# First version of a fused RWKV-6 block (layer norms, token shift, WKV scan, group norm, channel mix) in raw Bass, software-pipelined over eight chunks on five engines with hand-placed semaphores

A Trainium2 kernel in raw Bass, reviewed for correctness before it was run.

## The reference

~~~python
import numpy as np
import jax
import jax.numpy as jnp
def _softmax(x, axis=-1):
    return jax.nn.softmax(x, axis=axis)
def _gelu(x):
    return jax.nn.gelu(x, approximate=True)
def _silu(x):
    return jax.nn.silu(x)
def _sigmoid(x):
    return jax.nn.sigmoid(x)
def _layernorm(x, axis=-1, eps=1e-05):
    m = jnp.mean(x, axis=axis, keepdims=True)
    v = jnp.var(x, axis=axis, keepdims=True)
    return (x - m) / jnp.sqrt(v + eps)
def _scatter_add(tgt, idx, src, axis=0):
    return tgt.at[idx].add(src)
def _segment_sum(src, seg, n):
    return jax.ops.segment_sum(src, seg, n)
kernel_name = 'mk_xattn_seq_d1_seqx_r8_1d617c'
def setup_inputs(seed: int=0):
    np.random.seed(seed)
    _w = jnp.asarray
    def _rec_inputs():
        import jax
        import jax.numpy as jnp
        _rk = jax.random.key(seed)
        x = -0.0002928 + 1 * jax.random.normal(jax.random.fold_in(_rk, 1), (64, 64, 256), jnp.float32)
        _lenS = 64 - jax.random.randint(jax.random.fold_in(_rk, 7), (64,), 0, max(1, 64 // 4) + 1, jnp.int32)
        _lenS2 = 64 - jax.random.randint(jax.random.fold_in(_rk, 8), (64,), 0, max(1, 64 // 4) + 1, jnp.int32)
        _ctx_2048P = jax.random.normal(jax.random.fold_in(_rk, 11), (64, 16, 256), jnp.float32)
        _ctx_2048c = jax.random.dirichlet(jax.random.fold_in(_rk, 511), 0.3 * jnp.ones((16,), jnp.float32), (64, 64))
        _ctx_2048t = jnp.einsum('bsk,bkd->bsd', _ctx_2048c, _ctx_2048P)
        _ctx_2048t = _ctx_2048t * jax.lax.rsqrt(jnp.mean(jnp.square(_ctx_2048t)) + 1e-12) * 0.953939
        ctx_2048 = 0.000189249 + 0.0999589 * (_ctx_2048t + 0.3 * jax.random.normal(jax.random.fold_in(_rk, 611), (64, 64, 256), jnp.float32))
        return (x, ctx_2048)
    x, ctx_2048 = _rec_inputs()
    def _L0_xattn_setup():
        import jax, jax.numpy as jnp
        import numpy as np
        B, L, E, H = (4, 64, 256, 32)
        S = E // H
        EXTRA_MAA, EXTRA_DECAY = (32, 64)
        EPS = 1e-05
        def _ln(x, w, b):
            m = jnp.mean(x, axis=-1, keepdims=True)
            v = jnp.mean((x - m) ** 2, axis=-1, keepdims=True)
            return (x - m) * jax.lax.rsqrt(v + EPS) * w + b
        def _token_shift(xn, prev_row):
            first = (prev_row - xn[:, 0])[:, None]
            rest = xn[:, :-1] - xn[:, 1:]
            return jnp.concatenate([first, rest], axis=1)
        key = jax.random.key(seed)
        ks = jax.random.split(key, 24)
        rn = lambda k, shp, s=1.0: jax.random.normal(k, shp, dtype=jnp.float32) * s
        return dict(x=rn(ks[0], (B, L, E)), state=rn(ks[1], (B, 2 + S, E), 0.1), ln1_w=jnp.ones((E,), jnp.float32), ln1_b=jnp.zeros((E,), jnp.float32), ln2_w=jnp.ones((E,), jnp.float32), ln2_b=jnp.zeros((E,), jnp.float32), maa_x=rn(ks[2], (E,), 0.02), maa_w1=rn(ks[3], (E, 5 * EXTRA_MAA), 0.02), maa_w2=rn(ks[4], (5, EXTRA_MAA, E), 0.02), maa_stack=rn(ks[5], (5, E), 0.02), time_decay=rn(ks[6], (E,), 0.5), decay_w1=rn(ks[7], (E, EXTRA_DECAY), 0.02), decay_w2=rn(ks[8], (EXTRA_DECAY, E), 0.02), faaaa=rn(ks[9], (H, S), 0.1), Wr=rn(ks[10], (E, E), 0.02), Wk=rn(ks[11], (E, E), 0.02), Wv=rn(ks[12], (E, E), 0.02), Wg=rn(ks[13], (E, E), 0.02), Wo=rn(ks[14], (E, E), 0.02), gn_w=jnp.ones((E,), jnp.float32), gn_b=jnp.zeros((E,), jnp.float32), ffn_maa_k=rn(ks[15], (E,), 0.02), ffn_maa_r=rn(ks[16], (E,), 0.02), ffn_Wk=rn(ks[17], (E, E), 0.02), ffn_Wr=rn(ks[18], (E, E), 0.02), ffn_Wv=rn(ks[19], (E, E), 0.02), i=0)
    _L0_xattn_all = _L0_xattn_setup()
    _L0_xattn_in = {k: v for k, v in _L0_xattn_all.items() if k in ('ln1_w', 'ln1_b', 'ln2_w', 'ln2_b', 'maa_x', 'maa_w1', 'maa_w2', 'maa_stack', 'time_decay', 'decay_w1', 'decay_w2', 'faaaa', 'Wr', 'Wk', 'Wv', 'Wg', 'Wo', 'gn_w', 'gn_b', 'ffn_maa_k', 'ffn_maa_r', 'ffn_Wk', 'ffn_Wr', 'ffn_Wv')}
    del _L0_xattn_all
    return {'x': x, 'ctx_2048': ctx_2048, 'L0_xattn_ln1_w': _L0_xattn_in['ln1_w'], 'L0_xattn_ln1_b': _L0_xattn_in['ln1_b'], 'L0_xattn_ln2_w': _L0_xattn_in['ln2_w'], 'L0_xattn_ln2_b': _L0_xattn_in['ln2_b'], 'L0_xattn_maa_x': _L0_xattn_in['maa_x'], 'L0_xattn_maa_w1': _L0_xattn_in['maa_w1'], 'L0_xattn_maa_w2': _L0_xattn_in['maa_w2'], 'L0_xattn_maa_stack': _L0_xattn_in['maa_stack'], 'L0_xattn_time_decay': _L0_xattn_in['time_decay'], 'L0_xattn_decay_w1': _L0_xattn_in['decay_w1'], 'L0_xattn_decay_w2': _L0_xattn_in['decay_w2'], 'L0_xattn_faaaa': _L0_xattn_in['faaaa'], 'L0_xattn_Wr': _L0_xattn_in['Wr'], 'L0_xattn_Wk': _L0_xattn_in['Wk'], 'L0_xattn_Wv': _L0_xattn_in['Wv'], 'L0_xattn_Wg': _L0_xattn_in['Wg'], 'L0_xattn_Wo': _L0_xattn_in['Wo'], 'L0_xattn_gn_w': _L0_xattn_in['gn_w'], 'L0_xattn_gn_b': _L0_xattn_in['gn_b'], 'L0_xattn_ffn_maa_k': _L0_xattn_in['ffn_maa_k'], 'L0_xattn_ffn_maa_r': _L0_xattn_in['ffn_maa_r'], 'L0_xattn_ffn_Wk': _L0_xattn_in['ffn_Wk'], 'L0_xattn_ffn_Wr': _L0_xattn_in['ffn_Wr'], 'L0_xattn_ffn_Wv': _L0_xattn_in['ffn_Wv']}
def reference(x, ctx_2048, L0_xattn_ln1_w, L0_xattn_ln1_b, L0_xattn_ln2_w, L0_xattn_ln2_b, L0_xattn_maa_x, L0_xattn_maa_w1, L0_xattn_maa_w2, L0_xattn_maa_stack, L0_xattn_time_decay, L0_xattn_decay_w1, L0_xattn_decay_w2, L0_xattn_faaaa, L0_xattn_Wr, L0_xattn_Wk, L0_xattn_Wv, L0_xattn_Wg, L0_xattn_Wo, L0_xattn_gn_w, L0_xattn_gn_b, L0_xattn_ffn_maa_k, L0_xattn_ffn_maa_r, L0_xattn_ffn_Wk, L0_xattn_ffn_Wr, L0_xattn_ffn_Wv):
    import jax
    import jax.numpy as jnp
    def _L0_xattn_ref(x, state, ln1_w, ln1_b, ln2_w, ln2_b, maa_x, maa_w1, maa_w2, maa_stack, time_decay, decay_w1, decay_w2, faaaa, Wr, Wk, Wv, Wg, Wo, gn_w, gn_b, ffn_maa_k, ffn_maa_r, ffn_Wk, ffn_Wr, ffn_Wv, i):
        import jax, jax.numpy as jnp
        import numpy as np
        B, L, E, H = (4, 64, 256, 32)
        S = E // H
        EXTRA_MAA, EXTRA_DECAY = (32, 64)
        EPS = 1e-05
        def _ln(x, w, b):
            m = jnp.mean(x, axis=-1, keepdims=True)
            v = jnp.mean((x - m) ** 2, axis=-1, keepdims=True)
            return (x - m) * jax.lax.rsqrt(v + EPS) * w + b
        def _token_shift(xn, prev_row):
            first = (prev_row - xn[:, 0])[:, None]
            rest = xn[:, :-1] - xn[:, 1:]
            return jnp.concatenate([first, rest], axis=1)
        b, l = (x.shape[0], x.shape[1])
        i0 = (2 + S) * i + 0
        i1 = (2 + S) * i + 1
        xn = _ln(x, ln1_w, ln1_b)
        sx = _token_shift(xn, state[:, i1])
        xxx = jnp.tanh((xn + sx * maa_x) @ maa_w1).reshape(b, l, 5, 1, EXTRA_MAA)
        xxx = jnp.matmul(xxx, maa_w2).reshape(b, l, 5, E)
        x5 = xn[:, :, None] + sx[:, :, None] * (maa_stack + xxx)
        w = jnp.exp(-jnp.exp(time_decay + jnp.tanh(x5[:, :, 1] @ decay_w1) @ decay_w2))
        w = w.reshape(b, l, H, S)
        r = (x5[:, :, 3] @ Wr.T).reshape(b, l, H, S)
        k = (x5[:, :, 0] @ Wk.T).reshape(b, l, H, S)
        v = (x5[:, :, 2] @ Wv.T).reshape(b, l, H, S)
        g = jax.nn.silu(x5[:, :, 4] @ Wg.T)
        s0 = state[:, (2 + S) * i + 2:(2 + S) * (i + 1)].reshape(b, H, S, S)
        u = faaaa[None, :, :, None]
        def step(s, rkvw):
            r_t, k_t, v_t, w_t = rkvw
            a = k_t[:, :, :, None] * v_t[:, :, None, :]
            out = jnp.einsum('bhk,bhkd->bhd', r_t, u * a + s)
            return (a + w_t[:, :, :, None] * s, out)
        xs = tuple((jnp.moveaxis(t, 1, 0) for t in (r, k, v, w)))
        _, outs = jax.lax.scan(step, s0, xs)
        att = jnp.moveaxis(outs, 0, 1).reshape(b, l, E)
        a4 = att.reshape(b, l, H, S)
        m = jnp.mean(a4, axis=-1, keepdims=True)
        var = jnp.mean((a4 - m) ** 2, axis=-1, keepdims=True)
        att = ((a4 - m) * jax.lax.rsqrt(var + EPS)).reshape(b, l, E) * gn_w + gn_b
        x = x + att * g @ Wo.T
        xn2 = _ln(x, ln2_w, ln2_b)
        sx2 = _token_shift(xn2, state[:, i0])
        xk = xn2 + sx2 * ffn_maa_k
        xr = xn2 + sx2 * ffn_maa_r
        rr = jax.nn.sigmoid(xr @ ffn_Wr.T)
        kk = jnp.square(jax.nn.relu(xk @ ffn_Wk.T))
        x = x + rr * (kk @ ffn_Wv.T)
        return x
    x = _L0_xattn_ref(x, ctx_2048, L0_xattn_ln1_w, L0_xattn_ln1_b, L0_xattn_ln2_w, L0_xattn_ln2_b, L0_xattn_maa_x, L0_xattn_maa_w1, L0_xattn_maa_w2, L0_xattn_maa_stack, L0_xattn_time_decay, L0_xattn_decay_w1, L0_xattn_decay_w2, L0_xattn_faaaa, L0_xattn_Wr, L0_xattn_Wk, L0_xattn_Wv, L0_xattn_Wg, L0_xattn_Wo, L0_xattn_gn_w, L0_xattn_gn_b, L0_xattn_ffn_maa_k, L0_xattn_ffn_maa_r, L0_xattn_ffn_Wk, L0_xattn_ffn_Wr, L0_xattn_ffn_Wv, 0)
    return x
_drawn_inputs = setup_inputs
def setup_inputs(seed=0):
    import zlib
    import numpy as np
    out = dict(_drawn_inputs(seed))
    spreads = {'L0_xattn_ln1_w': (1.0, 0.561),
     'L0_xattn_ln1_b': (0.0, 0.562),
     'L0_xattn_ln2_w': (1.0, 0.6),
     'L0_xattn_ln2_b': (0.0, 0.8),
     'L0_xattn_gn_w': (1.0, 0.6),
     'L0_xattn_gn_b': (0.0, 0.8)}
    factors = {'ctx_2048': 6.391,
     'L0_xattn_maa_x': 8.0,
     'L0_xattn_maa_w1': 6.979,
     'L0_xattn_maa_w2': 6.961,
     'L0_xattn_maa_stack': 8.0,
     'L0_xattn_time_decay': 2.778,
     'L0_xattn_decay_w1': 8.0,
     'L0_xattn_decay_w2': 8.0,
     'L0_xattn_faaaa': 5.393,
     'L0_xattn_ffn_maa_k': 8.0,
     'L0_xattn_ffn_maa_r': 8.0,
     'L0_xattn_ffn_Wk': 3.049,
     'L0_xattn_ffn_Wr': 8.0,
     'L0_xattn_ffn_Wv': 2.824}
    for name, (base, spread) in spreads.items():
        noise = np.random.default_rng([zlib.crc32(name.encode()), seed]).standard_normal(out[name].shape)
        drawn = base * np.exp(spread * noise) if base else spread * noise
        out[name] = jnp.asarray(drawn.astype(out[name].dtype))
    for name, factor in factors.items():
        out[name] = (out[name] * factor).astype(out[name].dtype)
    return out
~~~

## The kernel

A first version; none has passed the check yet.

The kernel computes the whole block in fp32, eight sequences (512 tokens) at a time, in three overlapped stages: projections for chunk i, recurrence for chunk i-1, output and channel mix for chunk i-2. The WKV recurrence becomes a `tensor_tensor_scan` over (head, key) partitions. The initial state sits in column 0 of each sequence, and a zero decay there restarts the scan. The values are replicated over the key partitions by a DRAM round trip, and the sum over keys is a matmul with a 0/1 matrix. Four large buffers are aliased (`e_buf, kk_buf, xhat2, sx2 = tg, sq, ob, rk`) to fit SBUF.

~~~python
from contextlib import ExitStack
import concourse.bass as bass
from concourse import mybir
F32 = mybir.dt.float32
ALU = mybir.AluOpType
ACT = mybir.ActivationFunctionType
B, L, E, H = 64, 64, 256, 32
S = E // H
LORA, DECAY = 32, 64
EPS = 1e-5
P = 128
HF = E // P
NB = 8
T = NB * L
NCH = B // NB
TT = T // P
G4 = P // H
JH = S // G4
NQ = JH * HF
VECS = ["ln1_w", "ln1_b", "ln2_w", "ln2_b", "maa_x", "maa0", "maa1", "maa2", "maa3", "maa4",
        "time_decay", "u", "gn_w", "gn_b", "ffn_k", "ffn_r"]
COL = {name: HF * n for n, name in enumerate(VECS)}
MIX_K, MIX_W, MIX_V, MIX_R, MIX_G = range(5)
MIXES = [MIX_V, MIX_K, MIX_W, MIX_R, MIX_G]
LARGE = ["Wr", "Wk", "Wv", "Wg", "Wo", "Fk", "Fr", "Fv"]
def build(nc, x, prev, s0, vecs, w1, w2, dw1, dw2, large, consts, out):
    vscr = nc.dram_tensor("v_scratch", [2, H, S, T], F32, kind="Internal").ap()
    with ExitStack() as ctx:
        def sb(name, shape):
            return ctx.enter_context(nc.sbuf_tensor(name, shape, F32))
        def sem(name):
            return ctx.enter_context(nc.semaphore(name))
        prev_sb = sb("prev_sb", [P, 2, HF, B])
        s0_sb = sb("s0_sb", [P, HF, S, B])
        vec_sb = sb("vec_sb", [P, HF * len(VECS)])
        w1_sb = sb("w1_sb", [P, HF, 2 * P])
        w2_sb = sb("w2_sb", [P, 5, E])
        dw1_sb = sb("dw1_sb", [P, HF, P])
        dw2_sb = sb("dw2_sb", [P, E])
        large_sb = sb("large_sb", [P, len(LARGE), HF, E])
        const_sb = sb("const_sb", [P, 2 * P + HF * P + HF * H])
        gn_half = sb("gn_half", [P, 2 * HF])
        eps_sb = sb("eps_sb", [P, 1])
        neg_half = sb("neg_half", [P, TT])
        ident = const_sb[:, 0:P]
        head_mean = const_sb[:, P:2 * P]
        sum_k_wide = const_sb[:, 2 * P:2 * P + HF * P].rearrange("p (a m) -> p a m", a=HF)
        sum_k = const_sb[:, 2 * P + HF * P:].rearrange("p (a m) -> p a m", a=HF)
        x_tok = sb("x_tok", [P, 2, TT, E])
        st1 = sb("st1", [P, TT, 6])
        mv1 = sb("mv1", [P, TT, 2])
        rs1 = sb("rs1", [P, TT])
        xhat = sb("xhat", [P, TT, E])
        xnp = sb("xnp", [P, HF * NB, L + 1])
        sx = sb("sx", [P, HF, T])
        mix = sb("mix", [P, HF, T])
        th = sb("th", [P, 2, T])
        x5 = sb("x5", [P, 2, HF, T])
        v_sb = sb("v_sb", [P, JH, T])
        k_sb = sb("k_sb", [P, 2, HF, T])
        r_sb = sb("r_sb", [P, 2, HF, T])
        w_sb = sb("w_sb", [P, 2, HF, NB, L])
        thd = sb("thd", [P, T])
        rk = sb("rk", [P, HF, T])
        sg = sb("sg", [P, 2, JH, T])
        bonus = sb("bonus", [P, 2, JH, T])
        vrep = sb("vrep", [P, HF, S, T])
        kv = sb("kv", [P, 2, G4, NB, L])
        att = sb("att", [P, JH, T])
        sq = sb("sq", [P, JH, T])
        rstd = sb("rstd", [P, T])
        xres = sb("xres", [P, TT, E])
        st2 = sb("st2", [P, TT, 6])
        mv2 = sb("mv2", [P, TT, 2])
        rs2 = sb("rs2", [P, TT])
        xn2p = sb("xn2p", [P, HF * NB, L + 1])
        xk = sb("xk", [P, HF, T])
        xr = sb("xr", [P, HF, T])
        trr = sb("trr", [P, TT, E])
        ob = sb("ob", [P, TT, E])
        pa = ctx.enter_context(nc.psum_tensor("pa", [P, 2, T], F32))
        pb = ctx.enter_context(nc.psum_tensor("pb", [P, 2, T], F32))
        pc = ctx.enter_context(nc.psum_tensor("pc", [P, 2, T], F32))
        patt = ctx.enter_context(nc.psum_tensor("patt", [P, JH, T], F32))
        pc_tok = pc[:, :, :].rearrange("p a (t e) -> p (a t) e", e=E)
        in_small, in_w, in_large = sem("in_small"), sem("in_w"), sem("in_large")
        x_in = [sem("x_in0"), sem("x_in1")]
        res_in, v_stored, v_in, out_stored = sem("res_in"), sem("v_stored"), sem("v_in"), sem("out_stored")
        inited, halved, prev1_put, prev2_put, s0_put = [sem(n) for n in ("inited", "halved", "prev1_put", "prev2_put", "s0_put")]
        eps1_added, rstd1_ready, eps2_added, rstd2_ready = [sem(n) for n in ("eps1_added", "rstd1_ready", "eps2_added", "rstd2_ready")]
        st1_ready, mv1_ready, xhat_ready, sx_ready, mix_ready = [sem(n) for n in ("st1_ready", "mv1_ready", "xhat_ready", "sx_ready", "mix_ready")]
        mixed, x5_ready, rk_ready, bonus_ready, sg_ready = [sem(n) for n in ("mixed", "x5_ready", "rk_ready", "bonus_ready", "sg_ready")]
        kv_ready, state_ready, rs_ready = [sem(n) for n in ("kv_ready", "state_ready", "rs_ready")]
        att_ready, cen_ready, scaled, y_ready, x2_ready = [sem(n) for n in ("att_ready", "cen_ready", "scaled", "y_ready", "x2_ready")]
        st2_ready, mv2_ready, xhat2_ready, sx2_ready, xk_ready, xr_ready = [sem(n) for n in ("st2_ready", "mv2_ready", "xhat2_ready", "sx2_ready", "xk_ready", "xr_ready")]
        gated, out_ready = sem("gated"), sem("out_ready")
        xn_ready, th_ready, v_ready, k_ready, thd_ready, r_ready = [sem(n) for n in ("xn_ready", "th_ready", "v_ready", "k_ready", "thd_ready", "r_ready")]
        e_ready, w_ready, tg_ready, sq_ready, ln_ready, rstd_ready = [sem(n) for n in ("e_ready", "w_ready", "tg_ready", "sq_ready", "ln_ready", "rstd_ready")]
        xn2_ready, trr_ready, relu_ready, kk_ready = [sem(n) for n in ("xn2_ready", "trr_ready", "relu_ready", "kk_ready")]
        t1_done, w1_done, x_done, pv_done, pk_done, d1_done, pr_done, d2_done, pg_done, cb_done = [
            sem(n) for n in ("t1_done", "w1_done", "x_done", "pv_done", "pk_done", "d1_done", "pr_done", "d2_done", "pg_done", "cb_done")]
        summed, mean_done, var_done, wo_done, t2_done, rr_done, kk_done, y2_done = [
            sem(n) for n in ("summed", "mean_done", "var_done", "wo_done", "t2_done", "rr_done", "kk_done", "y2_done")]
        tg = sb("tg", [P, JH, T])
        e_buf, kk_buf, xhat2, sx2 = tg, sq, ob, rk
        def vec(name, half):
            return vec_sb[:, COL[name] + half:COL[name] + half + 1]
        def weight(name, kt):
            return large_sb[:, LARGE.index(name), kt, :]
        def by_seq(ap):
            return ap.rearrange("p (b t) -> p b t", b=NB)
        v_in_half = [v_in, sem("v_in1")]
        def x5_slot(n):
            return n % 2
        block = ctx.enter_context(nc.Block())
        @block.sync
        def _(sp):
            def load_x(c, p):
                if c >= 2:
                    sp.wait_ge(xhat_ready, TT * (c - 1))
                sp.dma_start(x_tok[:, p], x[c * T:(c + 1) * T, :].rearrange("(t p) e -> p t e", p=P)).then_inc(x_in[p], 16)
            def store_v(c, p):
                sp.wait_ge(v_ready, c + 1)
                for j in range(JH):
                    sp.dma_start(vscr[p, :, G4 * j:G4 * (j + 1), :].rearrange("h d t -> d h t"), v_sb[:, j, :]).then_inc(v_stored, 16)
            def load_v(c, p, half):
                if half == 0:
                    sp.wait_ge(v_stored, 16 * JH * (c + 1))
                if c >= 1:
                    sp.wait_ge(kv_ready, NQ * (c - 1) + (NQ - 1 if half == 0 else NQ))
                heads = H // HF
                src = vscr[p].rearrange("h d t -> h (d t)")[half * heads:(half + 1) * heads]
                src = src.unsqueeze(1).broadcast_to([heads, S, S * T])
                sp.dma_start(vrep[:, half].rearrange("p d t -> p (d t)"), src).then_inc(v_in_half[half], 16)
            def load_res(c, p):
                if c >= 1:
                    sp.wait_ge(out_ready, c)
                sp.dma_start(xres[:, :, :], x[c * T:(c + 1) * T, :].rearrange("(t p) e -> p t e", p=P)).then_inc(res_in, 16)
            def store_out(c, p):
                sp.wait_ge(out_ready, c + 1)
                sp.dma_start(out[c * T:(c + 1) * T, :].rearrange("(t p) e -> p t e", p=P), ob[:, :, :]).then_inc(out_stored, 16)
            load_x(0, 0)
            sp.dma_start(vec_sb[:, :], vecs).then_inc(in_small, 16)
            sp.dma_start(const_sb[:, :], consts).then_inc(in_small, 16)
            sp.dma_start(prev_sb[:, :, :, :], prev).then_inc(in_small, 16)
            sp.dma_start(w1_sb[:, :, :], w1).then_inc(in_w, 16)
            sp.dma_start(w2_sb[:, :, :], w2).then_inc(in_w, 16)
            sp.dma_start(dw1_sb[:, :, :], dw1).then_inc(in_w, 16)
            sp.dma_start(dw2_sb[:, :], dw2).then_inc(in_w, 16)
            sp.dma_start(large_sb[:, :, :, :], large).then_inc(in_large, 16)
            sp.dma_start(s0_sb[:, :, :, :], s0).then_inc(in_large, 16)
            def step(i, p):
                if i + 1 < NCH:
                    load_x(i + 1, 1 - p)
                if i < NCH:
                    store_v(i, p)
                if 0 <= i - 2:
                    store_out(i - 2, p)
                if 0 <= i - 1 < NCH:
                    load_res(i - 1, 1 - p)
                if i < NCH:
                    load_v(i, p, 0)
                    load_v(i, p, 1)
            for i in range(NCH + 2):
                step(i, i % 2)
            sp.wait_ge(out_stored, 16 * NCH)
            sp.wait_ge(v_stored, 16 * JH * NCH)
        @block.gpsimd
        def _(pool):
            pool.memset(w_sb[:, :, :, :, 0:1], 0.0).then_inc(inited, 1)
            pool.memset(eps_sb[:, :], EPS).then_inc(inited, 1)
            pool.memset(neg_half[:, :], -0.5).then_inc(inited, 1)
            pool.wait_ge(inited, 3)
            pool.wait_ge(in_small, 48)
            pool.tensor_scalar(gn_half[:, :], vec_sb[:, COL["gn_w"]:COL["gn_w"] + 2 * HF], 0.5, None, ALU.mult).then_inc(halved, 1)
            def put_prev(c, dst, row, done):
                src = prev_sb[:, row, :, c * NB:(c + 1) * NB]
                d = dst[:, :, 0:1].rearrange("p (a b) o -> p a (b o)", a=HF)
                pool.tensor_copy(d, src).then_inc(done, 1)
            def rstd_of(c, mv, rs, added, done, mv_ready):
                pool.wait_ge(mv_ready, c + 1)
                pool.tensor_scalar(rs[:, :], mv[:, :, 1], EPS, None, ALU.add).then_inc(added, 1)
                pool.wait_ge(added, c + 1)
                pool.tensor_tensor(rs[:, :], rs[:, :], neg_half[:, :], ALU.pow).then_inc(done, 1)
            def put_s0(c, q):
                j, half = divmod(q, HF)
                if c > 0 or q >= 2:
                    pool.wait_ge(summed, NQ * c + q - 1)
                pool.tensor_copy(kv[:, q % 2, :, :, 0],
                                 s0_sb[:, half, G4 * j:G4 * (j + 1), c * NB:(c + 1) * NB]).then_inc(s0_put, 1)
            def step(i, p):
                if i < NCH:
                    if i >= 1:
                        pool.wait_ge(x5_ready, 5 * i)
                    put_prev(i, xnp, 1, prev1_put)
                    rstd_of(i, mv1, rs1, eps1_added, rstd1_ready, mv1_ready)
                if 0 <= i - 1 < NCH:
                    if i == 1:
                        pool.wait_ge(in_large, 32)
                    put_s0(i - 1, 0)
                    put_s0(i - 1, 1)
                if 0 <= i - 2:
                    if i - 2 >= 1:
                        pool.wait_ge(xr_ready, i - 2)
                    put_prev(i - 2, xn2p, 0, prev2_put)
                    rstd_of(i - 2, mv2, rs2, eps2_added, rstd2_ready, mv2_ready)
                if 0 <= i - 1 < NCH:
                    put_s0(i - 1, 2)
                    put_s0(i - 1, 3)
            for i in range(NCH + 2):
                step(i, i % 2)
        @block.vector
        def _(dve):
            def layer_norm(c, src, st, mv, rs, dst, st_sem, mv_sem, rs_sem, done):
                for t in range(TT):
                    ins = dve.bn_stats(st[:, t, :], src[:, t, :])
                ins.then_inc(st_sem, 1)
                dve.wait_ge(st_sem, c + 1)
                for t in range(TT):
                    ins = dve.bn_aggr(mv[:, t, :], st[:, t, :])
                ins.then_inc(mv_sem, 1)
            def normalize(c, src, mv, rs, dst, rs_sem, done):
                dve.wait_ge(rs_sem, c + 1)
                for t in range(TT):
                    dve.tensor_scalar(dst[:, t, :], src[:, t, :], mv[:, t, 0:1], rs[:, t:t + 1],
                                      ALU.subtract, ALU.mult).then_inc(done, 1)
            def a_stats(c, p):
                dve.wait_ge(x_in[p], 16 * (c // 2 + 1))
                layer_norm(c, x_tok[:, p], st1, mv1, rs1, xhat, st1_ready, mv1_ready, rstd1_ready, xhat_ready)
            def a_norm(c, p):
                if c >= 1:
                    dve.wait_ge(t1_done, c)
                normalize(c, x_tok[:, p], mv1, rs1, xhat, rstd1_ready, xhat_ready)
            def a_shift(c, p):
                dve.wait_ge(xn_ready, HF * (c + 1))
                dve.wait_ge(prev1_put, c + 1)
                dve.tensor_tensor(sx[:, :, :].rearrange("p a (b t) -> p (a b) t", b=NB),
                                  xnp[:, :, 0:L], xnp[:, :, 1:L + 1], ALU.subtract).then_inc(sx_ready, 1)
                dve.wait_ge(sx_ready, c + 1)
                if c >= 1:
                    dve.wait_ge(w1_done, c)
                for a in range(HF):
                    ins = dve.scalar_tensor_tensor(out=by_seq(mix[:, a]), in0=by_seq(sx[:, a]), scalar=vec("maa_x", a),
                                                   in1=xnp[:, NB * a:NB * (a + 1), 1:L + 1], op0=ALU.mult, op1=ALU.add)
                ins.then_inc(mix_ready, 1)
            def a_mix(c, p, n):
                g = MIXES[n]
                src = pa if n == 0 else pb
                dve.wait_ge(x_done, 5 * c + n + 1)
                if n >= 2:
                    dve.wait_ge([pv_done, pk_done, d1_done][n - 2], c + 1)
                elif c >= 1:
                    dve.wait_ge([pg_done, pg_done][n], c)
                slot = x5_slot(n)
                for a in range(HF):
                    ins = dve.scalar_tensor_tensor(out=x5[:, slot, a], in0=src[:, a], scalar=vec(f"maa{g}", a),
                                                   in1=sx[:, a], op0=ALU.add, op1=ALU.mult)
                ins.then_inc(mixed, 1)
                dve.wait_ge(mixed, 5 * c + n + 1)
                dst = x5[:, slot].rearrange("p a (b t) -> p (a b) t", b=NB)
                dve.tensor_tensor(dst, dst, xnp[:, :, 1:L + 1], ALU.add).then_inc(x5_ready, 1)
            def a_rk(c, p):
                dve.wait_ge(r_ready, c + 1)
                dve.wait_ge(k_ready, c + 1)
                for a in range(HF):
                    ins = dve.scalar_tensor_tensor(out=rk[:, a], in0=r_sb[:, p, a], scalar=vec("u", a),
                                                   in1=k_sb[:, p, a], op0=ALU.mult, op1=ALU.mult)
                ins.then_inc(rk_ready, 1)
            def a_bonus(c, p):
                dve.wait_ge(cb_done, c + 1)
                dve.tensor_tensor(bonus[:, p], v_sb[:, :, :], pb[:, 0:1, :].broadcast_to([P, JH, T]), ALU.mult).then_inc(bonus_ready, 1)
            def a_gate(c, p):
                dve.wait_ge(tg_ready, c + 1)
                dve.scalar_tensor_tensor(out=sg[:, p], in0=tg[:, :, :], scalar=1.0, in1=pa[:, :, :],
                                         op0=ALU.add, op1=ALU.mult).then_inc(sg_ready, 1)
            def b_quad(c, p, q):
                j, half = divmod(q, HF)
                if q == 0:
                    dve.wait_ge(k_ready, c + 1)
                    dve.wait_ge(r_ready, c + 1)
                    dve.wait_ge(w_ready, c + 1)
                if q < HF:
                    dve.wait_ge(v_in_half[half], 16 * (c + 1))
                if c > 0 or q >= 2:
                    dve.wait_ge(summed, NQ * c + q - 1)
                buf = kv[:, q % 2]
                kk = by_seq(k_sb[:, p, half])[:, :, 0:L - 1]
                vv = vrep[:, half, G4 * j:G4 * (j + 1), :].rearrange("p d (b t) -> p d b t", b=NB)
                for d in range(G4):
                    ins = dve.tensor_tensor(buf[:, d, :, 1:L], vv[:, d, :, 0:L - 1], kk, ALU.mult)
                ins.then_inc(kv_ready, 1)
                dve.wait_ge(kv_ready, NQ * c + q + 1)
                dve.wait_ge(s0_put, NQ * c + q + 1)
                for d in range(G4):
                    flat = buf[:, d].rearrange("p b t -> p (b t)")
                    ins = dve.tensor_tensor_scan(flat, w_sb[:, p, half].rearrange("p b t -> p (b t)"), flat, 0.0, ALU.mult, ALU.add)
                ins.then_inc(state_ready, 1)
                dve.wait_ge(state_ready, NQ * c + q + 1)
                flat = buf.rearrange("p d b t -> p d (b t)")
                dve.tensor_tensor(flat, flat, r_sb[:, p, half:half + 1, :].broadcast_to([P, G4, T]), ALU.mult).then_inc(rs_ready, 1)
            def c_att(c, p):
                dve.wait_ge(summed, NQ * (c + 1))
                if c >= 1:
                    dve.wait_ge(wo_done, c)
                dve.wait_ge(bonus_ready, c + 1)
                dve.tensor_tensor(att[:, :, :], patt[:, :, :], bonus[:, p], ALU.add).then_inc(att_ready, 1)
            def c_center(c, p):
                dve.wait_ge(mean_done, c + 1)
                dve.tensor_tensor(att[:, :, :], att[:, :, :], pc[:, 0:1, :].broadcast_to([P, JH, T]), ALU.subtract).then_inc(cen_ready, 1)
            def c_gate(c, p):
                dve.wait_ge(rstd_ready, c + 1)
                dve.wait_ge(halved, 1)
                for j in range(JH):
                    ins = dve.scalar_tensor_tensor(out=att[:, j], in0=att[:, j], scalar=gn_half[:, j:j + 1],
                                                   in1=rstd[:, :], op0=ALU.mult, op1=ALU.mult)
                ins.then_inc(scaled, 1)
                dve.wait_ge(scaled, c + 1)
                dve.wait_ge(sg_ready, c + 1)
                for j in range(JH):
                    ins = dve.scalar_tensor_tensor(out=att[:, j], in0=att[:, j], scalar=gn_half[:, HF + j:HF + j + 1],
                                                   in1=sg[:, p, j], op0=ALU.add, op1=ALU.mult)
                ins.then_inc(y_ready, 1)
            def c_res(c, p):
                dve.wait_ge(wo_done, c + 1)
                dve.wait_ge(res_in, 16 * (c + 1))
                dve.tensor_tensor(xres[:, :, :], xres[:, :, :], pc_tok, ALU.add).then_inc(x2_ready, 1)
                dve.wait_ge(x2_ready, c + 1)
                layer_norm(c, xres, st2, mv2, rs2, xhat2, st2_ready, mv2_ready, rstd2_ready, xhat2_ready)
            def c_norm(c, p):
                if c >= 1:
                    dve.wait_ge(out_stored, 16 * c)
                normalize(c, xres, mv2, rs2, xhat2, rstd2_ready, xhat2_ready)
            def c_shift(c, p):
                dve.wait_ge(xn2_ready, HF * (c + 1))
                dve.wait_ge(prev2_put, c + 1)
                dve.tensor_tensor(sx2[:, :, :].rearrange("p a (b t) -> p (a b) t", b=NB),
                                  xn2p[:, :, 0:L], xn2p[:, :, 1:L + 1], ALU.subtract).then_inc(sx2_ready, 1)
                dve.wait_ge(sx2_ready, c + 1)
                for dst, name, done in ((xk, "ffn_k", xk_ready), (xr, "ffn_r", xr_ready)):
                    for a in range(HF):
                        ins = dve.scalar_tensor_tensor(out=by_seq(dst[:, a]), in0=by_seq(sx2[:, a]), scalar=vec(name, a),
                                                       in1=xn2p[:, NB * a:NB * (a + 1), 1:L + 1], op0=ALU.mult, op1=ALU.add)
                    ins.then_inc(done, 1)
            def c_out(c, p):
                dve.wait_ge(y2_done, c + 1)
                dve.wait_ge(trr_ready, c + 1)
                dve.scalar_tensor_tensor(out=trr[:, :, :], in0=trr[:, :, :], scalar=1.0, in1=pc_tok,
                                         op0=ALU.add, op1=ALU.mult).then_inc(gated, 1)
                dve.wait_ge(gated, c + 1)
                dve.scalar_tensor_tensor(out=ob[:, :, :], in0=trr[:, :, :], scalar=0.5, in1=xres[:, :, :],
                                         op0=ALU.mult, op1=ALU.add).then_inc(out_ready, 1)
            dve.wait_ge(in_small, 48)
            def step(i, p):
                A, Bc, C = i < NCH, 0 <= i - 1 < NCH, 0 <= i - 2
                a, b, c = i, i - 1, i - 2
                pb_, pcc = 1 - p, p
                if A: a_stats(a, p)
                if C: c_att(c, pcc)
                if A: a_norm(a, p)
                if C: c_center(c, pcc)
                if Bc: b_quad(b, pb_, 0)
                if A: a_shift(a, p)
                if C: c_gate(c, pcc)
                if A: a_mix(a, p, 0)
                if A: a_mix(a, p, 1)
                if C: c_res(c, pcc)
                if Bc: b_quad(b, pb_, 1)
                if A: a_mix(a, p, 2)
                if C: c_norm(c, pcc)
                if A: a_mix(a, p, 3)
                if Bc: b_quad(b, pb_, 2)
                if C: c_shift(c, pcc)
                if A: a_mix(a, p, 4)
                if A: a_rk(a, p)
                if Bc: b_quad(b, pb_, 3)
                if A: a_gate(a, p)
                if A: a_bonus(a, p)
                if C: c_out(c, pcc)
            for i in range(NCH + 2):
                step(i, i % 2)
        @block.scalar
        def _(act):
            def normed(c, src, dst, w, b, done):
                for a in range(HF):
                    act.activation(dst[:, NB * a:NB * (a + 1), 1:L + 1], by_seq(src[:, a]), ACT.Identity,
                                   bias=vec(b, a), scale=vec(w, a)).then_inc(done, 1)
            def a_xn(c, p):
                act.wait_ge(t1_done, c + 1)
                if c >= 1:
                    act.wait_ge(x5_ready, 5 * c)
                normed(c, pa, xnp, "ln1_w", "ln1_b", xn_ready)
            def a_tanh(c, p):
                act.wait_ge(w1_done, c + 1)
                act.activation(th[:, :, :], pb[:, :, :], ACT.Tanh).then_inc(th_ready, 1)
            def a_v(c, p):
                act.wait_ge(pv_done, c + 1)
                if c >= 1:
                    act.wait_ge(bonus_ready, c)
                    act.wait_ge(v_stored, 16 * JH * c)
                act.activation(v_sb[:, :, :], pa[:, :, :], ACT.Copy).then_inc(v_ready, 1)
            def a_k(c, p):
                act.wait_ge(pk_done, c + 1)
                if c >= 2:
                    act.wait_ge(kv_ready, NQ * (c - 1))
                act.activation(k_sb[:, p], pa[:, :, :], ACT.Copy).then_inc(k_ready, 1)
            def a_thd(c, p):
                act.wait_ge(d1_done, c + 1)
                act.activation(thd[:, :], pa[:, 0, :], ACT.Tanh).then_inc(thd_ready, 1)
            def a_r(c, p):
                act.wait_ge(pr_done, c + 1)
                if c >= 2:
                    act.wait_ge(rs_ready, NQ * (c - 1))
                act.activation(r_sb[:, p], pa[:, :, :], ACT.Copy).then_inc(r_ready, 1)
            def a_w(c, p):
                act.wait_ge(d2_done, c + 1)
                for a in range(HF):
                    ins = act.activation(e_buf[:, a], pb[:, a], ACT.Exp, bias=vec("time_decay", a))
                ins.then_inc(e_ready, 1)
                act.wait_ge(e_ready, c + 1)
                if c >= 2:
                    act.wait_ge(state_ready, NQ * (c - 1))
                if c < 2:
                    act.wait_ge(inited, 3)
                act.activation(w_sb[:, p, :, :, 1:L].rearrange("p a b t -> p (a b) t"),
                               e_buf[:, :, :].rearrange("p a (b t) -> p (a b) t", b=NB)[:, :, 0:L - 1],
                               ACT.Exp, scale=-1.0).then_inc(w_ready, 1)
            def a_tg(c, p):
                act.wait_ge(pg_done, c + 1)
                if c >= 1:
                    act.wait_ge(sg_ready, c)
                act.activation(tg[:, :, :], pa[:, :, :], ACT.Tanh, scale=0.5).then_inc(tg_ready, 1)
            def c_sq(c, p):
                act.wait_ge(cen_ready, c + 1)
                act.activation(sq[:, :, :], att[:, :, :], ACT.Square).then_inc(sq_ready, 1)
            def c_rstd(c, p):
                act.wait_ge(var_done, c + 1)
                if c >= 1:
                    act.wait_ge(scaled, c)
                act.activation(rstd[:, :], pc[:, 1, :], ACT.Ln, bias=eps_sb[:, 0:1]).then_inc(ln_ready, 1)
                act.wait_ge(ln_ready, c + 1)
                act.activation(rstd[:, :], rstd[:, :], ACT.Exp, scale=-0.5).then_inc(rstd_ready, 1)
            def c_xn(c, p):
                act.wait_ge(t2_done, c + 1)
                if c >= 1:
                    act.wait_ge(xr_ready, c)
                normed(c, pc, xn2p, "ln2_w", "ln2_b", xn2_ready)
            def c_rr(c, p):
                act.wait_ge(rr_done, c + 1)
                if c >= 1:
                    act.wait_ge(out_ready, c)
                act.activation(trr[:, :, :], pc_tok, ACT.Tanh, scale=0.5).then_inc(trr_ready, 1)
            def c_kk(c, p):
                act.wait_ge(kk_done, c + 1)
                if c >= 1:
                    act.wait_ge(y2_done, c)
                act.activation(kk_buf[:, :, :], pc[:, :, :], ACT.Relu).then_inc(relu_ready, 1)
                act.wait_ge(relu_ready, c + 1)
                act.activation(kk_buf[:, :, :], kk_buf[:, :, :], ACT.Square).then_inc(kk_ready, 1)
            act.wait_ge(in_small, 48)
            act.wait_ge(inited, 3)
            def step(i, p):
                A, C = i < NCH, 0 <= i - 2
                a, c = i, i - 2
                if A: a_xn(a, p)
                if C: c_sq(c, p)
                if C: c_rstd(c, p)
                if A: a_tanh(a, p)
                if A: a_v(a, p)
                if A: a_k(a, p)
                if C: c_xn(c, p)
                if A: a_thd(a, p)
                if C: c_rr(c, p)
                if A: a_r(a, p)
                if A: a_w(a, p)
                if C: c_kk(c, p)
                if A: a_tg(a, p)
            for i in range(NCH + 2):
                step(i, i % 2)
        @block.tensor
        def _(pe):
            def transposes(dst, src, done):
                for a in range(HF):
                    for t in range(TT):
                        ins = pe.transpose(dst[:, a, t * P:(t + 1) * P], src[:, t, a * P:(a + 1) * P], ident)
                ins.then_inc(done, 1)
            def project(dst, w, src, done):
                for m in range(HF):
                    for a in range(HF):
                        ins = pe.matmul(dst[:, m], w(a)[:, m * P:(m + 1) * P], src[:, a], start=(a == 0), stop=(a == HF - 1))
                ins.then_inc(done, 1)
            def project_tok(w, src, done):
                for t in range(TT):
                    for a in range(HF):
                        ins = pe.matmul(pc_tok[:, t], src[:, a, t * P:(t + 1) * P], w(a), start=(a == 0), stop=(a == HF - 1))
                ins.then_inc(done, 1)
            def t1(c, p):
                pe.wait_ge(xhat_ready, TT * (c + 1))
                if c >= 1:
                    pe.wait_ge(sg_ready, c)
                transposes(pa, xhat, t1_done)
            def w1_unit(c, p):
                pe.wait_ge(mix_ready, c + 1)
                if c >= 1:
                    pe.wait_ge(bonus_ready, c)
                project(pb, lambda a: w1_sb[:, a, :], mix, w1_done)
            def x_unit(c, p, n):
                g = MIXES[n]
                if n == 0:
                    pe.wait_ge(th_ready, c + 1)
                    pe.wait_ge(xn_ready, HF * (c + 1))
                elif n >= 2:
                    pe.wait_ge(mixed, 5 * c + n)
                dst = pa if n == 0 else pb
                for m in range(HF):
                    ins = pe.matmul(dst[:, m], w2_sb[:, g, m * P:(m + 1) * P], th[:, 0 if g < 4 else 1, :], start=True, stop=True)
                ins.then_inc(x_done, 1)
            def p_unit(c, p, n, name, freed, done):
                pe.wait_ge(x5_ready, 5 * c + n + 1)
                if freed is not None:
                    pe.wait_ge(freed, c + 1)
                project(pa, lambda a: weight(name, a), x5[:, x5_slot(n)], done)
            def d1(c, p):
                pe.wait_ge(x5_ready, 5 * c + 3)
                pe.wait_ge(k_ready, c + 1)
                for a in range(HF):
                    ins = pe.matmul(pa[:, 0], dw1_sb[:, a, :], x5[:, x5_slot(2), a], start=(a == 0), stop=(a == HF - 1))
                ins.then_inc(d1_done, 1)
            def d2(c, p):
                pe.wait_ge(thd_ready, c + 1)
                pe.wait_ge(mixed, 5 * (c + 1))
                for m in range(HF):
                    ins = pe.matmul(pb[:, m], dw2_sb[:, m * P:(m + 1) * P], thd[:, :], start=True, stop=True)
                ins.then_inc(d2_done, 1)
            def cb(c, p):
                pe.wait_ge(rk_ready, c + 1)
                pe.wait_ge(e_ready, c + 1)
                for a in range(HF):
                    ins = pe.matmul(pb[:, 0], sum_k_wide[:, a, :], rk[:, a], start=(a == 0), stop=(a == HF - 1))
                ins.then_inc(cb_done, 1)
            def sums(c, p, q):
                j, half = divmod(q, HF)
                pe.wait_ge(rs_ready, NQ * c + q + 1)
                if q == 0 and c >= 1:
                    pe.wait_ge(att_ready, c)
                for d in range(G4):
                    ins = pe.matmul(patt[d * H:(d + 1) * H, j, :], sum_k[:, half, :],
                                    kv[:, q % 2, d].rearrange("p b t -> p (b t)"), start=(half == 0), stop=(half == HF - 1))
                ins.then_inc(summed, 1)
            def mean(c, p):
                pe.wait_ge(att_ready, c + 1)
                if c >= 1:
                    pe.wait_ge(gated, c)
                for j in range(JH):
                    ins = pe.matmul(pc[:, 0], head_mean, att[:, j], start=(j == 0), stop=(j == JH - 1))
                ins.then_inc(mean_done, 1)
            def var(c, p):
                pe.wait_ge(sq_ready, c + 1)
                for j in range(JH):
                    ins = pe.matmul(pc[:, 1], head_mean, sq[:, j], start=(j == 0), stop=(j == JH - 1))
                ins.then_inc(var_done, 1)
            def wo(c, p):
                pe.wait_ge(y_ready, c + 1)
                project_tok(lambda a: weight("Wo", a), att, wo_done)
            def t2(c, p):
                pe.wait_ge(xhat2_ready, TT * (c + 1))
                transposes(pc, xhat2, t2_done)
            def rr(c, p):
                pe.wait_ge(xr_ready, c + 1)
                project_tok(lambda a: weight("Fr", a), xr, rr_done)
            def kk(c, p):
                pe.wait_ge(trr_ready, c + 1)
                project(pc, lambda a: weight("Fk", a), xk, kk_done)
            def y2(c, p):
                pe.wait_ge(kk_ready, c + 1)
                project_tok(lambda a: weight("Fv", a), kk_buf, y2_done)
            pe.wait_ge(in_small, 48)
            pe.wait_ge(in_w, 64)
            pe.wait_ge(in_large, 32)
            def step(i, p):
                A, Bc, C = i < NCH, 0 <= i - 1 < NCH, 0 <= i - 2
                a, b, c = i, i - 1, i - 2
                if C: mean(c, p)
                if A: t1(a, p)
                if C: var(c, p)
                if Bc: sums(b, 1 - p, 0)
                if A: w1_unit(a, p)
                if A: x_unit(a, p, 0)
                if A: x_unit(a, p, 1)
                if C: wo(c, p)
                if A: p_unit(a, p, 0, "Wv", None, pv_done)
                if A: x_unit(a, p, 2)
                if A: p_unit(a, p, 1, "Wk", v_ready, pk_done)
                if A: x_unit(a, p, 3)
                if Bc: sums(b, 1 - p, 1)
                if C: t2(c, p)
                if A: d1(a, p)
                if A: x_unit(a, p, 4)
                if A: p_unit(a, p, 3, "Wr", thd_ready, pr_done)
                if Bc: sums(b, 1 - p, 2)
                if C: rr(c, p)
                if C: kk(c, p)
                if A: d2(a, p)
                if A: p_unit(a, p, 4, "Wg", r_ready, pg_done)
                if Bc: sums(b, 1 - p, 3)
                if A: cb(a, p)
                if C: y2(c, p)
            for i in range(NCH + 2):
                step(i, i % 2)
def kernel(x, ctx_2048, **w):
    import numpy as np
    import concourse.bacc as bacc
    from concourse.bass_utils import run_bass_kernel_spmd as run
    w = {name[len("L0_xattn_"):]: np.asarray(a) for name, a in w.items()}
    x, state = np.asarray(x), np.asarray(ctx_2048)
    def halves(a):
        return np.ascontiguousarray(a.reshape(HF, P, -1).transpose(1, 0, 2))
    def dh(a):
        return a.reshape(*a.shape[:-1], H, S).swapaxes(-1, -2).reshape(a.shape)
    by_name = {"ln1_w": w["ln1_w"], "ln1_b": w["ln1_b"], "ln2_w": w["ln2_w"], "ln2_b": w["ln2_b"], "maa_x": w["maa_x"],
               **{f"maa{g}": w["maa_stack"][g] for g in range(5)}, "time_decay": w["time_decay"],
               "u": w["faaaa"].reshape(E), "gn_w": dh(w["gn_w"]), "gn_b": dh(w["gn_b"]),
               "ffn_k": w["ffn_maa_k"], "ffn_r": w["ffn_maa_r"]}
    vecs = np.concatenate([by_name[n].reshape(HF, P).T for n in VECS], axis=1)
    w1 = np.zeros((E, 2 * P), np.float32)
    w1[:, 0:5 * LORA] = w["maa_w1"]
    w2 = np.zeros((P, 5, E), np.float32)
    for g in range(5):
        row = LORA * g if g < 4 else 0
        w2[row:row + LORA, g] = w["maa_w2"][g]
    dw1 = np.zeros((E, P), np.float32)
    dw1[:, 0:DECAY] = w["decay_w1"]
    dw2 = np.zeros((P, E), np.float32)
    dw2[0:DECAY] = w["decay_w2"]
    mats = {"Wr": w["Wr"].T, "Wk": w["Wk"].T, "Wv": dh(w["Wv"].T), "Wg": dh(w["Wg"].T), "Wo": dh(w["Wo"]).T,
            "Fk": w["ffn_Wk"].T, "Fr": w["ffn_Wr"].T, "Fv": w["ffn_Wv"].T}
    large = np.stack([halves(mats[n]) for n in LARGE], axis=1)
    prev = np.stack([halves(state[:, row].T) for row in range(2)], axis=1)
    s0 = halves(state[:, 2:2 + S].reshape(B, E, S).transpose(1, 2, 0).reshape(E, S * B))
    rows = np.arange(P)
    head_mean = (rows[:, None] % H == rows[None, :] % H) / np.float32(S)
    wide = np.stack([(rows[:, None] // S + a * (P // S) == rows[None, :] % H) for a in range(HF)], axis=1)
    narrow = wide[:, :, 0:H]
    consts = np.concatenate([np.eye(P), head_mean, wide.reshape(P, -1), narrow.reshape(P, -1)], axis=1).astype(np.float32)
    arrays = {"x": x.reshape(B * L, E), "prev": prev, "s0": s0.reshape(P, HF, S, B), "vecs": vecs, "w1": halves(w1), "w2": w2,
              "dw1": halves(dw1), "dw2": dw2, "large": large, "consts": consts}
    nc = bacc.Bacc("TRN2", target_bir_lowering=False, num_devices=1)
    args = []
    for name in list(arrays):
        a = np.ascontiguousarray(arrays.pop(name))
        arrays["in_" + name] = a
        args.append(nc.dram_tensor("in_" + name, a.shape, F32, kind="ExternalInput").ap())
    args.append(nc.dram_tensor("out", (B * L, E), F32, kind="ExternalOutput").ap())
    build(nc, *args)
    r = run(nc, [arrays], core_ids=[0])
    return r.results[0]["out"].reshape(B, L, E)
~~~

## The check

The check is the build for the chip, then a run in the instruction-level simulator with its race detector on. The run must end, and the outputs must be finite and agree with the reference within bounds. The ways it can end:

A. it passes
B. a data race: two accesses to the same memory (SBUF, PSUM or DRAM) that nothing orders, a PSUM bank conflict among them
C. a semaphore race: a wait that different increments can meet, or an increment or clear that is not ordered with a wait and can change what the wait sees
D. deadlock or hang: instructions wait on each other for ever, whether the build finds the cycle, the simulator stops, or the run times out
E. NaN or inf turns up in an output or on the way
F. wrong values: finite, but they differ from the reference by more than the check allows
G. a read of memory that was never written or still holds another tile's data, or an access out of bounds
H. the build refuses the kernel: no space, an operand or instruction that the hardware rules do not allow, or a check of the builder such as low-precision accumulation
I. the chip stops the program with an error

## The review, before the run

**Space.** The SBUF tensors add up to about 209.8 KB per partition. The Trainium skill's SBUF page leaves about 208 KiB (212,992 bytes), so they fit with roughly 3 KB spare. `pa`, `pb`, `pc` and `patt` take two banks each, all eight. About 80 semaphores are used.

**Aliases.**
- `tg`/`e_buf`: `a_w(c)` has no direct wait on `a_gate(c-1)`. It waits `d2_done`, and PE reached `d2(c)` only after `t1(c)` waited `sg_ready >= c`. Ordered.
- `sq`/`kk_buf`: `c_sq(c)` waits `cen_ready`, which needs `mean_done(c)`. `mean(c)` follows `y2(c-1)` on PE.
- `ob`/`xhat2`: `c_norm` waits `out_stored >= 16*c`. `c_out` waits `y2_done`, which is after `t2` read `xhat2`.
- `rk`/`sx2`: `a_bonus(c)` waits `cb_done`, so the next `c_shift` cannot overtake `cb`.

**PSUM.**
- `pa`: each rewrite waits for its reader: `sg_ready`, `xn_ready`, `x5_ready`, `v_ready`, `k_ready`, `thd_ready`, `r_ready`.
- `pb`: rewrites are covered by `bonus_ready`, `th_ready`, `mixed >= 5c+n` and `e_ready`.
- `pc`: `gated` frees it for `mean`. Centring reads bank 0 and `var` writes bank 1.
- `patt`: `att_ready >= c` guards `sums` at q=0. Its four matmuls start in different 32-partition quadrants. The skill's PSUM page clears written-bits per bank and quadrant, so the open groups do not disturb each other.

**Recurrence buffers.**
- `kv[:, q % 2]` is rewritten after `summed >= NQ*c + q - 1`, which is exactly quad q-2. Pool's `put_s0` uses the same count.
- Pool writes column 0 and DVE writes columns 1:L, so the bytes are disjoint. The scan waits on both `kv_ready` and `s0_put`.
- `vrep` half 0 is last read at q=2 and half 1 at q=3. The waits `NQ*(c-1)+3` and `+4` match.
- `vscr[p]` is overwritten at c. `store_v(c)` waits `v_ready`, which descends from `a_mix(c, 0)`, after DVE had consumed both halves of chunk c-2.
- `k_sb`, `r_sb` and `w_sb` wait for chunk c-2 through `kv_ready`, `rs_ready` and `state_ready`.

**Same-engine read after write.** DVE, ACT and Pool wait on their own semaphores (`st_ready`, `mixed`, `scaled`, `gated`, `ln_ready`, `relu_ready`, `eps_added`) or return through another engine. The one unsynchronised reuse is `a_tg` overwriting `e_buf` after ACT itself read it, a write after read in program order.

**Semaphores.** Each compute semaphore has one producer engine. DMA semaphores shared by several transfers are waited at the full total (48, 64, 32, `16*JH*(c+1)`).

**Deadlock.** The five step orders were traced together, the tail steps 8 and 9 included. Pool's `put_s0(b, 2)` follows `rstd_of(i-2)`, which needs `c_res`; DVE runs `c_res` before `b_quad(b, 2)`. SP's late `load_v(i)` is needed only in DVE step i+1. No cycle was found.

**Layouts and numerics.**
- `dh` permutes the columns of Wv and Wg, the gn vectors and the input side of Wo to (d, h). This matches `patt[d*H:(d+1)*H, j]` and `head_mean`.
- Column t of `w_sb` holds the decay of t-1, and column 0 is zero, so the scan yields the state before each token. The `u` term comes through `cb`.
- The halves in `gn_half` and in `c_out` cancel the `tanh + 1` forms.
- A large decay underflows to zero, which is harmless. No uninitialised column is read.

**Least trusted.** The builder's view of a few forms. The SBUF side stays `[128, 512]` against a DRAM `[4, 32, 512]` in `store_v`, and `[128, 4096]` against `[16, 8, 4096]` in `load_v`. Element counts and order agree, and keeping partitions in dim 0 is what the skill's DMA page asks for. The `(b o)` merge in `put_prev`, the Pool `ALU.pow`, and matmul output at partition 96 are the other build risks.

Chances: A 62%, B 9%, C 3%, D 3%, E 2%, F 6%, G 2%, H 12%, I 1%.

Forecast: A

## The result

The version failed with a data race.

~~~text
RaceCondition: Single-core race (core 0)
WRITE(tg) without proper synchronization with prior op READ(tg) which is Activation instruction #10, but this WRITE is only synchronized with Activation instructions through #9.
Prior Instruction I-1664 : ACT Activation wait:S[inited]>=3 out=[dt.float32@w_sb_set+1:[[2048, 128], [64, 16], [1, 63]]] in=[dt.float32@tg_set:[[1024, 128], [64, 16], [1, 63]], 0, -1, 0] func=ActivationFunctionType.Exp  update:S[w_ready]++1
Current Instruction I-1666 : ACT Activation wait:S[pg_done]>=1 out=[dt.float32@tg_set:[[1024, 128], [1, 1024]]] in=[dt.float32@pa_set:[[1024, 128], [1, 1024]], 0, 0.5, 0] func=ActivationFunctionType.Tanh  update:S[tg_ready]++1
~~~

## The repair

A later version passed the same check. Against the failing version:

~~~diff
--- before.py
+++ after.py
@@ -262,6 +262,8 @@
             def a_rk(c, p):
                 dve.wait_ge(r_ready, c + 1)
                 dve.wait_ge(k_ready, c + 1)
+                if c >= 2:
+                    dve.wait_ge(xr_ready, c - 1)
                 for a in range(HF):
                     ins = dve.scalar_tensor_tensor(out=rk[:, a], in0=r_sb[:, p, a], scalar=vec("u", a),
                                                    in1=k_sb[:, p, a], op0=ALU.mult, op1=ALU.mult)
@@ -426,8 +428,7 @@
                                ACT.Exp, scale=-1.0).then_inc(w_ready, 1)
             def a_tg(c, p):
                 act.wait_ge(pg_done, c + 1)
-                if c >= 1:
-                    act.wait_ge(sg_ready, c)
+                act.wait_ge(w_ready, c + 1)
                 act.activation(tg[:, :, :], pa[:, :, :], ACT.Tanh, scale=0.5).then_inc(tg_ready, 1)
             def c_sq(c, p):
                 act.wait_ge(cen_ready, c + 1)
~~~

## Which parts matter

Each of these was run through the same check:

- only the part of the repair at lines 265 to 265 (from `for a in range(HF):`) of the failing version: failed with a data race, as before
- only the part of the repair at lines 429 to 430 (from `if c >= 1:`) of the failing version: passed the check

## Why

**The two accesses.** `e_buf` is not a buffer of its own: `e_buf, kk_buf, xhat2, sx2 = tg, sq, ob, rk`. In `a_w`, ACT writes `e_buf` with two Exp instructions, one per half, and signals `e_ready`. It waits for that, and a third Exp reads `e_buf` and writes `w_sb`, signalling `w_ready`. In the scalar step, `a_tg` is the next thing after `a_w` in trip 0, and it writes `tg`, the same bytes. Its waits are `act.wait_ge(pg_done, c + 1)` and, for c >= 1, `act.wait_ge(sg_ready, c)`. Neither says that the third Exp has finished reading.

**Counting the tool's numbers.** In trip 0, `C` is false, so ACT runs only stage A. `a_xn` gives activations 1 and 2, `a_tanh` 3, `a_v` 4, `a_k` 5, `a_thd` 6 and `a_r` 7. The two Exps of `a_w` are 8 and 9, its third Exp is 10, and `a_tg` is 11. The wait `act.wait_ge(e_ready, c + 1)` covers instruction 9, hence "only synchronized with Activation instructions through #9". Instruction 10 is the READ(tg). The current instruction's `wait:S[pg_done]>=1` matches c = 0.

**Why no other engine closes the gap.** `pg_done` comes from PE's `p_unit(a, p, 4, "Wg", r_ready, pg_done)`. That waits for `x5_ready` and `r_ready`, and on PE it follows `d2`. All of these can be complete before instruction 10 ends. The semaphore that marks its end, `w_ready`, is waited for only by DVE in `b_quad` at q == 0, one step later. PE's `cb` waits `e_ready`, but that marks instruction 9, and `cb` comes after `pg_done` in PE order.

**The old guard.** `sg_ready >= c` orders `a_tg(c)` after DVE's read of `tg` in `a_gate(c-1)`. It stands too late to protect that read, because `a_w(c)` has already overwritten the same bytes. That reuse is ordered elsewhere: `t1(c)` waits `sg_ready >= c`, `d2(c)` follows on PE, and `a_w(c)` waits `d2_done`.

**The repair.** `act.wait_ge(w_ready, c + 1)` makes `a_tg(c)` wait for the completion of the Exp that reads `e_buf`. It adds real ordering rather than hiding the report. It cannot deadlock, since the increment belongs to an earlier ACT instruction. The part at lines 429 to 430 passed by itself. That part also drops the `sg_ready` wait, which the path through `t1` makes redundant. Adding the new wait while keeping the old one was not run.

**The other part.** `dve.wait_ge(xr_ready, c - 1)` in `a_rk` guards the alias `rk`/`sx2`: `c_shift(c-2)` reads `sx2` on DVE and `a_rk(c)` then overwrites it. Alone it failed as before, and without it the kernel passed, so the check does not need it. The code offers a reason. Between those two calls, `a_mix(a, p, 4)` makes DVE wait for `mixed`, raised by a DVE instruction issued after the `sx2` reads. The tool's "through #9" suggests that such a wait counts for every earlier compute instruction of that engine.

**Not settled.** No run shows whether the overlap ever changed a value.

## On a chip

Nothing shown proves harm on a chip: the Trainium skill's page "VectorE: DVE Perf Modes" measures stale data for a read after a write on one engine, while this is a write after a read, which it does not cover. The skill's page "ScalarE: Activation LUTs" says back-to-back ACTIVATEs overlap by about 93 ns, so, once `pg_done` is met, the Tanh may start before the Exp has ended. Whether its writes could reach `tg` bytes the Exp has yet to read is not measured, and since both walk the buffer in the same direction it may be harmless.

## The review in hindsight

The review found the exact place and let it go: "The one unsynchronised reuse is `a_tg` overwriting `e_buf` after ACT itself read it, a write after read in program order." It assumed that program order on one engine orders a read before a later write, and it gave B only 9%.

The review gives nothing to support that. The kernel itself waits on its own engine's semaphores before several reads of what that engine has just written, with `e_ready`, `ln_ready` and `relu_ready`. An alias whose only cover was issue order was the exception that needed a closing wait. Listing the waits of `a_tg` against the last reader of `tg` would have shown that `w_ready` is never waited for on ACT.

The alias list looked at `tg`/`e_buf` only across chunks, `a_w(c)` against `a_gate(c-1)`, and wrote "Ordered". The reuse inside one chunk, `a_w` then `a_tg`, was left out of that list. The `rk`/`sx2` entry likewise covered one direction, `c_shift` after `cb`, and not `a_rk` after the `sx2` reads. That second omission made no difference to the check, since the kernel passed without the added wait.

The rest of the review was not contradicted by the run that passed with only the waits of `a_tg` changed.

## What to carry to other kernels

When two names share one buffer, list every read and write under both names in program order and look for an ordering between each write and every earlier access that touches the same bytes, and between each read and the write it depends on, including pairs on the same engine and in the same trip. Under this race detector, issue order on ACT did not order a write after a read; a wait on the semaphore raised by the reader did, and the pass without the `a_rk` wait suggests that one raised by a later compute instruction of that engine counts too. A guard on an aliased buffer belongs before the first write under either name, and each later overwrite needs its own check against every reader of the bytes it replaces.
